# A change to a kernel

A Trainium2 kernel in Tile. Each change is traced through the code before it is run; then its result is given, and at the end why.

## The inputs

The reference program's inputs, by name, type and shape:

~~~text
x: float32 [4, 512, 256]
ctx_1024: float32 [4, 1024, 256]
mask_BxSxS2_bf1: bool [4, 512, 1024]
L0_xattn_w_sim: float32 [768]
L0_xattn_b_sim: float32 [1]
L0_xattn_W_qv: float32 [1024, 256]
L0_xattn_b_qv: float32 [256]
L0_ffn_gate_w: float32 [12, 256]
L0_ffn_expert_bias: float32 [12]
L0_ffn_w1: float32 [8, 512, 256]
L0_ffn_w2: float32 [8, 256, 512]
L1_xattn_Wq: float32 [256, 256]
L1_xattn_Wkv: float32 [256, 512]
L1_xattn_Wo: float32 [256, 256]
L1_ffn_Wg: float32 [256, 8]
L1_ffn_alpha: float32 [8]
L1_ffn_ln_w: float32 [8, 256]
L1_ffn_ln_b: float32 [8, 256]
L1_ffn_fc1_w: float32 [8, 256, 1024]
L1_ffn_fc1_b: float32 [8, 1024]
L1_ffn_fc2_w: float32 [8, 1024, 256]
L1_ffn_fc2_b: float32 [8, 256]
~~~

## The kernel

This version passes the check below. Parts that the changes do not touch are left out, as marked.

~~~python
from contextlib import ExitStack
import concourse.bass as bass
import concourse.tile as tile
from concourse import mybir
from concourse.masks import make_identity, make_upper_triangular
from concourse._compat import with_exitstack
F32 = mybir.dt.float32
BF16 = mybir.dt.bfloat16
I32 = mybir.dt.int32
U8 = mybir.dt.uint8
AF = mybir.ActivationFunctionType
ALU = mybir.AluOpType
AX = mybir.AxisListType
PSUM = bass.MemoryType.PSUM
P = 128
NB = 4
S = 512
NT = S // P
M = 1024
NJ = M // P
D = 256
NC = D // P
NH = 4
HD = 64
EX = 8
ET0 = 12
FF0 = 512
FF1 = 1024
EPS = 1e-5
REGION = NB * S
ROW = D + 2
TILES = NB * S * 2 // P + EX - 1
RING = 3
W1ROW = NC * FF1 + 2 * NC + FF1 // P
ATT_SCALE = 0.125
MASKED = 3.0e38
LEAST = -1.0e38
TAKEN = -3.0e38
AMONG = (2, 1, 1, 2, 0)
QUERIES = 0
AHEAD = (2, 2)
PIECES = (2, 1, 1, 2, 1, 3)
LEFT = 4 * sum(AHEAD) - sum(PIECES) - 2
GROUPS = ((28, 32), (35 - sum(AHEAD), 37 - sum(AHEAD)))
@with_exitstack
def two_layers(ctx: ExitStack, tc: tile.TileContext, io, out):
    nc = tc.nc
    const = ctx.enter_context(tc.tile_pool(name="const", bufs=1))
    res = ctx.enter_context(tc.tile_pool(name="res", bufs=1))
    k8 = ctx.enter_context(tc.tile_pool(name="k8", bufs=6))
    big = ctx.enter_context(tc.tile_pool(name="big", bufs=2))
    k4 = ctx.enter_context(tc.tile_pool(name="k4", bufs=12))
    sm = ctx.enter_context(tc.tile_pool(name="sm", bufs=4))
    ps_s = ctx.enter_context(tc.tile_pool(name="ps_s", bufs=2, space=PSUM))
    ps_t = ctx.enter_context(tc.tile_pool(name="ps_t", bufs=2, space=PSUM))
    ps_m = ctx.enter_context(tc.tile_pool(name="ps_m", bufs=2, space=PSUM))
    dram = ctx.enter_context(tc.tile_pool(name="dram", bufs=1, space=bass.MemoryType.DRAM))
    def t8(shape, name, dt=F32):
        return k8.tile(shape, dt, tag="k8", name=name)
    def t4(shape, name, dt=F32):
        return k4.tile(shape, dt, tag="k4", name=name)
    def tbig(name):
        return big.tile([P, NJ, S], F32, tag="big", name=name)
    def tsmall(shape, tag, dt=F32):
        return sm.tile(shape, dt, tag=tag, name=tag, bufs=2 if tag[:3] in ("rt_", "tp_", "tt_") else None)
    def score_ps(name):
        return ps_s.tile([P, 2, 512], F32, tag="s", name=name)
    def tr_ps(name):
        return ps_t.tile([P, 512], F32, tag="t", name=name)
    def mm_ps(name):
        return ps_m.tile([P, 512], F32, tag="m", name=name)
    ident = const.tile([P, P], F32, tag="ident", name="ident")
    make_identity(nc, ident)
    ones = const.tile([P, P], F32, tag="ones", name="ones")
    nc.gpsimd.memset(ones, 1.0)
    eps = const.tile([P, 1], F32, tag="eps", name="eps")
    nc.gpsimd.memset(eps, EPS)
    desc_i = const.tile([P, ET0], I32, tag="desc_i", name="desc_i")
    nc.gpsimd.iota(desc_i, [[-1, ET0]], base=ET0, channel_multiplier=0)
    desc = const.tile([P, ET0], F32, tag="desc", name="desc")
    nc.gpsimd.tensor_copy(desc, desc_i)
    before = const.tile([P, P], F32, tag="before", name="before")
    make_upper_triangular(nc, before, 1.0, diag=False)
    token_i = const.tile([P, NB * NT + 1], I32, tag="token_i", name="token_i")
    nc.gpsimd.iota(token_i, [[P, NB * NT + 1]], base=0, channel_multiplier=1)
    token = const.tile([P, NB * NT + 1], F32, tag="token", name="token")
    nc.gpsimd.tensor_copy(token, token_i)
    spare = token[:, NB * NT : NB * NT + 1]
    spare_neg = const.tile([P, 1], F32, tag="spare_neg", name="spare_neg")
    nc.gpsimd.tensor_scalar(spare_neg, spare, -1.0, None, ALU.mult)
    base_i = const.tile([P, ET0], I32, tag="base_i", name="base_i")
    nc.gpsimd.iota(base_i, [[REGION, ET0]], base=0, channel_multiplier=0)
    base = const.tile([P, ET0], F32, tag="base", name="base")
    nc.gpsimd.tensor_copy(base, base_i)
    tile_i = const.tile([P, TILES], I32, tag="tile_i", name="tile_i")
    nc.gpsimd.iota(tile_i, [[1, TILES]], base=0, channel_multiplier=0)
    tile_f = const.tile([P, TILES], F32, tag="tile_f", name="tile_f")
    nc.gpsimd.tensor_copy(tile_f, tile_i)
    rows = dram.tile([EX * REGION, ROW], F32, tag="rows", name="rows")
    ys = dram.tile([2 * NB * S, D], F32, tag="ys", name="ys")
    zeros = const.tile([P, ROW], F32, tag="zeros", name="zeros")
# ... lines 102 to 104 left out
    def after(a, b, why):
        info = mybir.DependencyInfo(mybir.DependencyClass.Sync, mybir.DependencyReason.DATA)
        tc.add_manual_dep(a.ins, b.ins.name, info, reason=why)
    def small(name, shape, src, queue=nc.sync):
        t = const.tile(shape, F32, tag=name, name=name)
        queue.dma_start(out=t, in_=src)
        return t
    nc.scalar.activation(const.tile([P, 1], F32, tag="root", name="root"), eps, AF.Sqrt, bias=eps)
# ... lines 113 to 115 left out
    def load_ctxn(b):
        t = t8([P, NJ, D], f"ctxn_{b}")
        nc.sync.dma_start(out=t, in_=io["ctx"][b].rearrange("(j p) d -> p j d", p=P))
        ctxn[b] = t
    def load_x(b):
        t = res.tile([P, NT, D], F32, tag=f"x{b}", name=f"x_{b}")
        nc.sync.dma_start(out=t, in_=io["x"][b].rearrange("(t p) d -> p t d", p=P))
        x.append(t)
    def load_ctxT(b):
        t = res.tile([P, NC, M], F32, tag=f"ctxT{b}", name=f"ctxT_{b}")
        ctxT.append(t)
        return nc.sync.dma_start(out=t, in_=io["ctxT"][b].rearrange("(c p) m -> p c m", p=P))
    load_x(0)
    wsim = small("wsim", [P, 3, NC], io["w_sim"], nc.scalar)
    bsim = small("bsim", [P, 1], io["b_sim"].partition_broadcast(P), nc.scalar)
    bqv = small("bqv", [P, D], io["b_qv"].partition_broadcast(P), nc.gpsimd)
    wsim_row = small("wsim_row", [P, D], io["w_sim_row"].partition_broadcast(P), nc.gpsimd)
    load_ctxT(0)
    load_x(1)
    load_ctxn(0)
    wqv = t8([P, 8, D], "wqv")
    nc.sync.dma_start(out=wqv, in_=io["W_qv"].rearrange("(k p) d -> p k d", p=P))
    load_ctxT(1)
    for b in range(2, NB):
        load_x(b)
        last_load = load_ctxT(b)
    gate_w = small("gate_w", [P, NC, ET0], io["gate_wT"].rearrange("(c p) e -> p c e", p=P))
    gate_b = small("gate_b", [ET0, 1], io["expert_bias"])
    wg = small("wg", [P, NC, EX], io["Wg"].rearrange("(c p) e -> p c e", p=P))
    alpha = small("alpha", [P, EX], io["alpha"].partition_broadcast(P))
    fc2b = small("fc2b", [EX, D], io["fc2_b"])
    wq = small("wq", [P, NC, D], io["Wq"].rearrange("(c p) n -> p c n", p=P))
    wkv = small("wkv", [P, NC, 2 * D], io["Wkv"].rearrange("(c p) n -> p c n", p=P))
    wo = small("wo", [P, NC, D], io["Wo"].rearrange("(c p) n -> p c n", p=P))
    fills = []
    for e in range(EX):
        i = nc.gpsimd.dma_start(
            out=rows[e * REGION : (e + 1) * REGION, :].rearrange("(p k) r -> p k r", p=P),
            in_=zeros.unsqueeze(1).to_broadcast([P, REGION // P, ROW]),
        )
        after(i, last_load, "the first loads go before")
        fills.append(i)
    ys_fill = nc.gpsimd.dma_start(
        out=ys[:, :].rearrange("(p k) d -> p k d", p=P),
        in_=zeros[:, 0:D].unsqueeze(1).to_broadcast([P, 2 * NB * S // P, D]),
    )
    after(ys_fill, last_load, "the first loads go before")
    last_norm = []
    def layernorm(src, name, behind=None):
        st = tsmall([P, NT, 6], "ln_st")
        mv = tsmall([P, NT, 2], "ln_mv")
        for t in range(NT):
            i = nc.vector.bn_stats(out=st[:, t, :], in_=src[:, t, :])
            if behind is not None:
                after(i, behind, "a transfer does not hold up what VectorE has to do before")
            nc.vector.bn_aggr(out=mv[:, t, :], in_=st[:, t, :])
        sd = tsmall([P, NT], "ln_sd")
        nc.scalar.activation(sd, mv[:, :, 1], AF.Sqrt, bias=eps)
        rs = tsmall([P, NT], "ln_rs")
        nc.vector.reciprocal(rs, sd)
        dst = t4([P, NT, D], name)
        for t in range(NT):
            i = nc.vector.tensor_scalar(
                dst[:, t, :], src[:, t, :], mv[:, t, 0:1], rs[:, t : t + 1], ALU.subtract, ALU.mult
            )
        last_norm.append(i)
        return dst
    def transposed(src, name):
        for c in range(NC):
            pt = tr_ps(f"{name}_{c}")
            for t in range(NT):
                nc.tensor.transpose(pt[:, bass.ts(t, P)], src[:, t, bass.ts(c, P)], ident)
            yield c, pt
    def to_sbuf(dst, src, name, only=None):
        for c, pt in transposed(src, name):
            if only is not None:
                L1.turned = only(dst[:, c, :], pt)
            elif c % 2 == 0:
                nc.vector.tensor_copy(dst[:, c, :], pt)
            else:
                nc.scalar.copy(dst[:, c, :], pt)
        return dst
    def softmax_exp(dst, src, scale, negmax):
        tot = tsmall([P, 1], "sx_tot")
        nc.scalar.activation(dst, src, AF.Exp, bias=negmax, scale=scale, accum_out=tot)
        rt = tsmall([P, 1], "sx_rt")
        nc.vector.reciprocal(rt, tot)
        nc.vector.tensor_scalar(dst, dst, rt, None, ALU.mult)
    def turn_probs(dst, p, t, name):
        for g in range(2):
            pt = tr_ps(f"{name}_{g}")
            for j in range(4):
                nc.tensor.transpose(pt[:, bass.ts(j, P)], p[:, bass.ts(4 * g + j, P)], ident)
            d = dst[:, 4 * g : 4 * g + 4, bass.ts(t, P)]
            s = pt.rearrange("p (j n) -> p j n", n=P)
            if g == 0:
                nc.vector.tensor_copy(d, s)
            else:
                nc.scalar.copy(d, s)
    def sim_norm(b, behind=None):
        return dict(b=b, xn=layernorm(x[b], f"xn0_{b}", behind))
    def sim_prep(st):
        b, xn = st["b"], st["xn"]
        eT = t4([P, NC, S], f"eT_{b}")
        qT = t4([P, NC, S], f"q0T_{b}")
        for c, pt in transposed(xn, f"eTp_{b}"):
            st["scaled"] = nc.vector.tensor_copy(eT[:, c, :], pt)
            scaled = nc.scalar.activation(
                qT[:, c, :], pt, AF.Identity, bias=wsim[:, 1, c : c + 1], scale=wsim[:, 2, c : c + 1]
            )
        i = nc.gpsimd.tensor_tensor(x[b], x[b], bqv.unsqueeze(1).to_broadcast([P, NT, D]), ALU.add)
        after(i, scaled, "not beside VectorE's copies")
        st.update(eT=eT, qT=qT, negmax=tsmall([P, NT], "s0_negmax"))
    def sim_rows(st):
        b, xn = st["b"], st["xn"]
        r = tsmall([P, NT], "s0_r")
        for t in range(NT):
            junk = t4([P, D], f"junk_{b}_{t}")
            nc.vector.tensor_tensor_reduce(
                junk, xn[:, t, :], wsim_row, 1.0, 0.0, ALU.mult, ALU.add, r[:, t : t + 1]
            )
        st["r"] = r
    def sim_scores(st, t):
        b = st["b"]
        sp = score_ps(f"s0_{b}_{t}")
        for c in range(NC):
            for h in range(2):
                nc.tensor.matmul(
                    sp[:, h, :], st["qT"][:, c, bass.ts(t, P)], ctxT[b][:, c, bass.ts(h, 512)],
                    start=(c == 0), stop=(c == NC - 1),
                )
        spf = sp.rearrange("p h n -> p (h n)")
        nm = st["negmax"][:, t : t + 1]
        nc.vector.tensor_reduce(nm, spf, AX.X, ALU.max, negate=True)
        p = t4([P, M], f"p0_{b}_{t}")
        softmax_exp(p, spf, 1.0, nm)
        return p
    def sim_finish(st):
# ... lines 254 to 257 left out
        nc.vector.tensor_reduce(m1, mx, AX.X, ALU.max)
        gp = tr_ps(f"g0_{b}")
        nc.tensor.transpose(gp[0:1, 0:P], m1, ident)
        g = tsmall([1, 1], "b0_g")
        nc.vector.tensor_reduce(g, gp[0:1, 0:P], AX.X, ALU.max, negate=True)
        hq = t4([P, NC, S], f"hqT_{b}")
        eh = t4([P, NC, S], f"ehT_{b}")
        def attend(c):
            op = mm_ps(f"hq_{b}_{c}")
            for j in range(NJ):
                nc.tensor.matmul(
                    op, ctxn[b][:, j, bass.ts(c, P)], aT[:, j, :], start=(j == 0), stop=(j == NJ - 1)
                )
            nc.scalar.copy(hq[:, c, :], op)
            st["attended"] = nc.vector.tensor_tensor(eh[:, c, :], op, eT[:, c, :], ALU.mult)
# ... lines 273 to 280 left out
        nc.scalar.activation(eb, mx, AF.Exp, bias=gb, accum_out=es)
# ... lines 282 to 291 left out
        hr = sm.tile([1, D], F32, tag="b0_hr", name=f"b0_hr_{b}", bufs=1)
        nc.vector.tensor_scalar(hr, hp[0:1, 0:D], rt, None, ALU.mult)
        ops = {}
        def products(t, k, last):
            if not last:
                ops[t] = mm_ps(f"hcq_{b}_{t}")[:, 0:D]
            op = ops[t]
            for c in range(NC):
                for i, (l, w) in enumerate(k):
                    nc.tensor.matmul(
                        op, l[:, c, bass.ts(t, P)], w(c), start=(not last and c == 0 and i == 0),
                        stop=(last and c == NC - 1),
                    )
# ... lines 305 to 313 left out
        weff = sm.tile([P, NC, D], F32, tag="weff", name=f"weff_{b}", bufs=1)
# ... lines 315 to 328 left out
        def scores(b, t):
            ps[b, t] = sim_scores(st[b], t)
        def turns(b, t):
            if t == 0:
                st[b]["aT"] = tbig(f"a0T_{b}")
            turn_probs(st[b]["aT"], ps.pop((b, t)), t, f"a0t_{b}_{t}")
        def step():
            if route is not None:
                next(route)
# ... lines 338 to 390 left out
    def ctx_room(k, shape, name):
        return res.tile(shape, F32, tag=f"ctxT{k}", name=name)
# ... lines 393 to 423 left out
        st.update(b=b, kT=kT, v=v, copied=copied)
        yield
    def mha_kvs(sts, bs):
        for b in bs:
            sts[b] = {}
            yield from mha_kv(b, sts[b])
    def mha_mask(b):
        mask = t4([P, NT, M], f"mask_{b}", U8)
        nc.gpsimd.dma_start(out=mask, in_=io["mask"][b].rearrange("(t p) m -> p t m", p=P))
        return mask
    def mha_bias(st, t):
        if t == 0:
            st["mbias"] = t8([P, NT, M], f"mbias_{st['b']}", BF16)
        return nc.vector.tensor_scalar(
            st["mbias"][:, t, :], st["mask"][:, t, :], 1.0, MASKED, ALU.subtract, ALU.mult
        )
    def mha_q(st):
        b = st["b"]
        xn = layernorm(x[b], f"xn2_{b}")
        nc.scalar.activation(const.tile([P, 1], F32, tag="exp", name="exp"), xn[:, 0, 0:1], AF.Exp)
        yield
        xT = t4([P, NC, S], f"xn2T_{b}")
        for c, pt in transposed(xn, f"xn2Tp_{b}"):
            if c == 0:
                st["turned"] = nc.vector.tensor_copy(xT[:, c, :], pt)
            else:
                nc.scalar.copy(xT[:, c, :], pt)
        yield
        st["qT"] = t4([P, NC, S], f"q2T_{b}")
        for n in range(NC):
            op = mm_ps(f"q_{b}_{n}")
            for c in range(NC):
                nc.tensor.matmul(
                    op, wq[:, c, bass.ts(n, P)], xT[:, c, :], start=(c == 0), stop=(c == NC - 1)
                )
            nc.scalar.copy(st["qT"][:, n, :], op)
        yield
    def mha_q_pieces(b, sts):
        st = sts[b]
        def behind(i):
            after(i, sts[b - 1]["unit"], "a piece to a unit")
# ... lines 465 to 472 left out
        sd = tsmall([P, NT], "ln_sd")
        nc.scalar.activation(sd, mv[:, :, 1], AF.Sqrt, bias=eps)
        rs = tsmall([P, NT], "ln_rs")
        behind(nc.vector.reciprocal(rs, sd))
        xn = t4([P, NT, D], f"xn2_{b}")
        for t in range(NT):
            nc.vector.tensor_scalar(
                xn[:, t, :], x[b][:, t, :], mv[:, t, 0:1], rs[:, t : t + 1], ALU.subtract, ALU.mult
            )
        yield
        xT = t4([P, NC, S], f"xn2T_{b}")
        for c, pt in transposed(xn, f"xn2Tp_{b}"):
            nc.vector.tensor_copy(xT[:, c, :], pt)
            yield
        st["qT"] = t4([P, NC, S], f"q2T_{b}")
        for n in range(NC):
            op = mm_ps(f"q_{b}_{n}")
            for c in range(NC):
                nc.tensor.matmul(
                    op, wq[:, c, bass.ts(n, P)], xT[:, c, :], start=(c == 0), stop=(c == NC - 1)
                )
            if n == 0:
                nc.vector.tensor_copy(st["qT"][:, n, :], op)
            else:
                nc.scalar.copy(st["qT"][:, n, :], op)
            yield
    def mha_scores(st, n, t):
        b = st["b"]
        sps = [score_ps(f"s2_{b}_{n}_{t}_{r}") for r in range(2)]
        for k in range(2):
            for r in range(2):
                at = slice(r * HD, r * HD + HD)
                nc.tensor.matmul(
                    sps[r][:, k, :], st["qT"][at, n, bass.ts(t, P)], st["kT"][at, n, bass.ts(k, 512)],
                    start=True, stop=True,
                )
        ps = []
        tot = sm.tile([P, 2], F32, tag="s2_tot", name=f"s2_tot_{b}_{n}_{t}", bufs=6)
        for r in range(2):
            p = t4([P, M], f"p2_{b}_{n}_{t}_{r}")
            nm = tsmall([P, 1], "s2_nm")
            nc.vector.tensor_tensor_reduce(
                p, sps[r].rearrange("p h n -> p (h n)"), st["mbias"][:, t, :],
                -ATT_SCALE, -ATT_SCALE * LEAST, ALU.add, ALU.min, nm,
            )
            nc.scalar.activation(p, p, AF.Exp, bias=nm, scale=-1.0, accum_out=tot[:, r : r + 1])
            ps.append(p)
        st["unit"] = nc.vector.reciprocal(tot, tot)
        return ps, tot
    def mha_turn(aT, p, name, ev):
        for g in range(2):
            pt = tr_ps(f"{name}_{g}")
            for j in range(4):
                nc.tensor.transpose(pt[:, bass.ts(j, P)], p[:, bass.ts(4 * g + j, P)], ident)
            d = aT[:, 512 * g : 512 * g + 512]
            if ev + g == 0:
                nc.vector.tensor_copy(d, pt)
            else:
                nc.scalar.copy(d, pt)
    def mha_turns(st, n, t, ps):
        b = st["b"]
        aT = tbig(f"a2T_{b}_{n}_{t}").rearrange("p (r k) s -> p r (k s)", r=2)
        for r, p in enumerate(ps):
            yield aT
            mha_turn(aT[:, r, :], p, f"a2t_{b}_{n}_{t}_{r}", r)
        yield
    def mha_values(st, n, t, aT, tot):
        b = st["b"]
        op2 = mm_ps(f"o_{b}_{n}_{t}")
        op = op2[:, 0:P]
        rs = sm.tile([P, 2, HD], F32, tag="s2_rs", name=f"s2_rs_{b}_{n}_{t}", bufs=3)
        nc.gpsimd.tensor_copy(rs, tot.unsqueeze(2).to_broadcast([P, 2, HD]))
        for j in range(NJ):
            for r in range(2):
                nc.tensor.matmul(
                    op[r * HD : r * HD + HD, :], st["v"][:, j, bass.ts(2 * n + r, HD)], aT[:, r, bass.ts(j, P)],
                    start=(j == 0), stop=(j == NJ - 1),
                )
        if n == 0:
            st["oT"] = sm.tile([P, NC, P], F32, tag="weff", name=f"oT_{b}_{t}", bufs=1)
        nc.tensor.transpose(op2[:, P : 2 * P], rs.rearrange("p r h -> p (r h)"), ident)
        rT = sm.tile([P, P], F32, tag="s2_rT", name=f"s2_rT_{b}_{n}_{t}", bufs=2)
        nc.scalar.copy(rT, op2[:, P : 2 * P])
        nc.vector.tensor_tensor(st["oT"][:, n, :], op, rT, ALU.mult)
    def mha_out(st, t):
        b = st["b"]
        op = mm_ps(f"wo_{b}_{t}")[:, 0:D]
        for c in range(NC):
            nc.tensor.matmul(op, st["oT"][:, c, :], wo[:, c, :], start=(c == 0), stop=(c == NC - 1))
        return nc.vector.tensor_tensor(x[b][:, t, :], op, x[b][:, t, :], ALU.add)
    def layer1_attention(sts):
        units = []
        for b in range(NB):
            units += [(b, t, n) for t in range(NT) for n in range(NC)]
        ps, aTs = {}, {}
        routes, queries = {}, None
        kvs = mha_kvs(sts, (NB - 1,))
        done = None
        for i in range(len(units) + 4):
            if i < len(units):
                b, t, n = units[i]
                ps[i] = mha_scores(sts[b], n, t)
                unit = sts[b]
                if i + 1 < len(units) and units[i + 1][0] > 0 and units[i + 1][2] == 0:
                    bias = mha_bias(sts[units[i + 1][0]], units[i + 1][1])
                    after(bias, done, "a piece to a unit")
                done = sts[b]["unit"]
            if i < 3:
                next(kvs)
            if 0 <= i - 2 < len(units):
                b, t, n = units[i - 2]
                turns = mha_turns(sts[b], n, t, ps[i - 2][0])
                aTs[i - 2] = next(turns)
# ... lines 586 to 615 left out
            if k == 0 and 0 <= b < NB:
                routes[b] = route_steps(L1, b)
                next(routes[b])
        scatter_pending(2, L1.normed)
        for n in PIECES:
            for _ in range(n):
                next(tiles, None)
            for route in routes.values():
                next(route, None)
            if len(L1.run) < NB:
                scatter_pending(2, L1.turned)
            if len(L1.run) == NB and L1.table is None:
                L1.table = tile_table(L1)
                scatter_pending(2, L1.tabled)
        for i in L1.biased:
            scatter_pending(2, i)
        for _ in range(LEFT):
            next(tiles)
        return slots, tiles
    def top2(lg, ne, pick):
        shape = [P, NT, ne]
        by_e = desc[:, ET0 - ne :].unsqueeze(1).to_broadcast(shape)
        def over(v):
            return v.unsqueeze(2).to_broadcast(shape)
        m = []
        l = lg
        for k in range(2):
            mk = tsmall([P, NT], f"tp_m{k}")
            nc.vector.tensor_reduce(mk, l, AX.X, ALU.max)
            o = pick[:, k]
            nc.vector.tensor_tensor(o, l, over(mk), ALU.is_equal)
            nc.vector.tensor_tensor(o, o, by_e, ALU.mult)
            at = tsmall([P, NT], f"tp_at{k}")
            nc.vector.tensor_reduce(at, o, AX.X, ALU.max)
            nc.vector.tensor_tensor(o, o, over(at), ALU.is_equal)
            m.append(mk)
            if k == 0:
                l = tsmall(shape, "tp_l")
                nc.vector.scalar_tensor_tensor(l, o, TAKEN, lg, ALU.mult, ALU.add)
        d = tsmall([P, NT], "tp_d")
        nc.vector.tensor_tensor(d, m[1], m[0], ALU.subtract)
        e = tsmall([P, NT], "tp_e")
        nc.scalar.activation(e, d, AF.Exp)
        den = tsmall([P, NT], "tp_den")
        nc.vector.tensor_scalar(den, e, 1.0, None, ALU.add)
        w = tsmall([P, 2, NT], "tp_w")
        nc.vector.reciprocal(w[:, 0], den)
        nc.vector.tensor_tensor(w[:, 1], e, w[:, 0], ALU.mult)
        return w
    class Layer:
        def __init__(self, n, ne, nf, w, bias):
            self.n, self.ne, self.nf, self.w, self.bias = n, ne, nf, w, bias
            self.run = []
            self.state = {}
            self.done = None
            self.table = None
            self.first = (0, 0, 0) if n == 0 else (0, 0, 1)
            self.spread = []
            self.held = const.tile([P, RING], F32, tag=f"held{n}", name=f"held{n}")
            for s, e in enumerate(self.first):
                nc.gpsimd.memset(self.held[:, s : s + 1], float(e))
    L0 = Layer(0, ET0, FF0 // P, gate_w, gate_b)
    L1 = Layer(1, EX, FF1 // P, wg, None)
    scatters, row_loads, y_stores = [], [], []
    pending = []
    def scatter_pending(n, behind=None):
        for f, k, t in pending[:n]:
            i = f(k, t)
            if behind is not None:
                after(i, behind, "a few scatters with each unit")
        del pending[:n]
    def route_norm(L, b):
        st = tsmall([P, NT, 6], "ln_st")
        mv = tsmall([P, NT, 2], "ln_mv")
        for t in range(NT):
            nc.vector.bn_stats(out=st[:, t, :], in_=x[b][:, t, :])
            nc.vector.bn_aggr(out=mv[:, t, :], in_=st[:, t, :])
        sd = tsmall([P, NT], "ln_sd")
        nc.scalar.activation(sd, mv[:, :, 1], AF.Sqrt, bias=eps)
        rs = tsmall([P, NT], "ln_rs")
        nc.vector.reciprocal(rs, sd)
# ... lines 697 to 699 left out
        else:
            xn = t4([P, NT, D], f"xn3_{b}")
            v2 = tsmall([P, NT], "rt_v2")
            nc.vector.tensor_tensor(v2, mv[:, :, 1], rs, ALU.mult)
            nc.vector.tensor_tensor(v2, v2, rs, ALU.mult)
            sd2 = tsmall([P, NT], "rt_sd2")
            nc.scalar.activation(sd2, v2, AF.Sqrt, bias=eps)
            rz = tsmall([P, NT], "rt_rz")
            nc.vector.reciprocal(rz, sd2)
# ... lines 709 to 712 left out
        for k in range(2):
            for t in range(NT):
                if L.n == 1:
                    nc.gpsimd.tensor_scalar(buf[:, k, t, 0:D], xn[:, t, :], rz[:, t : t + 1], None, ALU.mult)
                elif k == 1:
                    nc.gpsimd.tensor_copy(buf[:, 1, t, 0:D], xn[:, t, :])
            at = token[:, b * NT : (b + 1) * NT]
            if L.n == 0 and k == 1:
                nc.gpsimd.tensor_scalar(buf[:, k, :, D], at, float(NB * S), None, ALU.add)
            else:
                nc.gpsimd.tensor_copy(buf[:, k, :, D], at)
        L.state[b] = dict(xn=xn, buf=buf)
    def route_steps(L, b):
        ne = L.ne
        route_norm(L, b)
        yield
        if L.n == 1 and b + 1 < NB:
            yield
        only = nc.vector.tensor_copy if L.n == 1 and b + 1 == NB else None
        xT = to_sbuf(t4([P, NC, S], f"xn{L.n}rT_{b}"), L.state[b]["xn"], f"xn{L.n}rTp_{b}", only)
        yield
        lt_ps = mm_ps(f"lgT{L.n}_{b}")[0:ne, :]
        for c in range(NC):
            nc.tensor.matmul(lt_ps, L.w[:, c, :], xT[:, c, :], start=(c == 0), stop=(c == NC - 1))
        lt = t4([ET0, S], f"lgTs{L.n}_{b}")[0:ne, :]
        if L.bias is not None:
            nc.vector.tensor_scalar(lt, lt_ps, L.bias, None, ALU.add)
        else:
            nc.vector.tensor_copy(lt, lt_ps)
        yield
        lgp = mm_ps(f"lg{L.n}_{b}")[:, 0 : NT * ne].rearrange("p (t e) -> p t e", e=ne)
        for t in range(NT):
            nc.tensor.transpose(lgp[:, t, :], lt[:, bass.ts(t, P)], ident[0:ne, 0:ne])
        lg = tsmall([P, NT, ne], "rt_lg")
        nc.vector.tensor_copy(lg, lgp)
        st = L.state.pop(b)
        buf, xn = st["buf"], st["xn"]
        shape = [P, 2, NT, ne]
        pick = tsmall(shape, "rt_pick")
        w = top2(lg, ne, pick)
        cnt = tsmall([P, NT, ne], "rt_cnt")
        nc.vector.tensor_tensor(cnt, pick[:, 0], pick[:, 1], ALU.add)
        yield
        if L.n == 1 and b + 1 < NB:
            yield
        pp = mm_ps(f"pos{L.n}_{b}")
        at_ps = pp[:, 0 : NT * ne].rearrange("p (t e) -> p t e", e=ne)
        tot = pp[:, NT * ne : 2 * NT * ne].rearrange("p (t e) -> p t e", e=ne)
        nc.tensor.matmul(at_ps, before, cnt, start=True, stop=True)
        nc.tensor.matmul(tot, ones, cnt, start=True, stop=True)
        r = const.tile([P, NT + 1, ne], F32, tag=f"run{L.n}{b}", name=f"run{L.n}_{b}")
        nc.vector.tensor_copy(r[:, 0, :], L.run[b - 1] if b else base[:, 0:ne])
        for t in range(NT):
            nc.vector.tensor_tensor(r[:, t + 1, :], tot[:, t, :], r[:, t, :], ALU.add)
        L.run.append(r[:, NT, :])
        at = tsmall([P, NT, ne], "rt_atp")
        nc.vector.tensor_tensor(at, at_ps, r[:, 0:NT, :], ALU.add)
        tmp = tsmall(shape, "rt_tmp")
        nc.vector.tensor_tensor(tmp, pick, at.unsqueeze(1).to_broadcast(shape), ALU.mult)
        pos = tsmall([P, 2, NT], "rt_pos")
        nc.vector.tensor_reduce(pos, tmp, AX.X, ALU.add)
        pos_i = tsmall([P, 2, NT], "rt_posi", I32)
        L.placed = nc.vector.tensor_copy(pos_i, pos)
        wk = tsmall([P, 2, NT], "rt_wk")
        if L.n == 0:
            nc.vector.tensor_copy(buf[:, :, :, D + 1], w)
            nc.vector.tensor_reduce(wk, pick[:, :, :, EX:], AX.X, ALU.add)
            nc.vector.tensor_tensor(wk, wk, w, ALU.mult)
            wz = tsmall([P, NT], "rt_wz")
            nc.vector.tensor_tensor(wz, wk[:, 0], wk[:, 1], ALU.add)
        else:
            al = alpha.unsqueeze(1).unsqueeze(1).to_broadcast(shape)
            tmp2 = tsmall(shape, "rt_tmp2")
            nc.vector.tensor_tensor(tmp2, pick, al, ALU.mult)
            nc.vector.tensor_reduce(wk, tmp2, AX.X, ALU.add)
            nc.vector.tensor_tensor(wk, wk, w, ALU.mult)
            nc.vector.tensor_copy(buf[:, :, :, D + 1], wk)
        def scatter(k, t):
            i = nc.gpsimd.indirect_dma_start(
                out=rows[:, :],
                out_offset=bass.IndirectOffsetOnAxis(ap=pos_i[:, k, t : t + 1], axis=0),
                in_=buf[:, k, t, :], in_offset=None,
                bounds_check=EX * REGION - 1, oob_is_err=False,
# ... lines 796 to 800 left out
            tc.add_to_no_dep_group("rows", i.ins)
            scatters.append(i)
            if b == NB - 1:
                L.spread.append(i)
            return i
        pending.extend((scatter, k, t) for k in range(2) for t in range(NT))
        if L.n == 0:
            scatter_pending(len(pending))
        elif b + 1 == NB:
            scatter_pending(2)
        if L.n == 0:
            for t in range(NT):
                xs = x[b][:, t, :]
                i = nc.vector.scalar_tensor_tensor(xs, xn[:, t, :], wz[:, t : t + 1], xs, ALU.mult, ALU.add)
                after(i, L.placed, "the rows' places first")
            yield
            return
        nc.vector.tensor_tensor(pick, pick, wk.unsqueeze(3).to_broadcast(shape), ALU.mult)
        comb = tsmall([P, NT, EX], "rt_comb")
        nc.vector.tensor_tensor(comb, pick[:, 0], pick[:, 1], ALU.add)
        yield
        cp = tr_ps(f"cT_{b}")
        for k in range(NT):
            nc.tensor.transpose(cp[0:EX, bass.ts(k, P)], comb[:, k, :], ident)
        cT = t4([EX, S], f"combT_{b}")
        nc.scalar.copy(cT, cp[0:EX, :])
        yield
        L.biased = []
        for k in range(0, NT, 2):
            if k > 0 and b + 1 < NB:
                yield
            op = mm_ps(f"b2_{b}_{k}")
            for j in range(2):
                nc.tensor.matmul(
                    op[:, bass.ts(j, D)], cT[:, bass.ts(k + j, P)], fc2b, start=True, stop=True
                )
            xs = x[b][:, k : k + 2, :]
            L.biased.append(nc.vector.tensor_tensor(xs, op.rearrange("p (j d) -> p j d", d=D), xs, ALU.add))
        written.append(
            nc.sync.dma_start(out=flat[b * S : (b + 1) * S, :].rearrange("(t p) d -> p t d", p=P), in_=x[b])
        )
        yield
    def tile_table(L):
        lim = L.run[NB - 1][:, 0:EX]
        big_shape = [P, TILES, EX]
        n = tsmall([P, EX], "tt_n")
        i = nc.vector.tensor_tensor(n, lim, base[:, 0:EX], ALU.subtract)
        after(i, L.placed, "the rows' places first")
        if L.done is not None:
            nc.vector.tensor_tensor(n, n, L.done[:, 0:EX], ALU.subtract)
        nc.vector.tensor_scalar(n, n, float(P - 1), None, ALU.add)
        n_i = tsmall([P, EX], "tt_ni", I32)
        nc.vector.tensor_copy(n_i, n)
        nc.vector.tensor_scalar(n_i, n_i, 7, None, ALU.logical_shift_right)
# ... lines 855 to 858 left out
        for e in range(1, EX):
            nc.vector.tensor_tensor(c[:, e : e + 1], c[:, e - 1 : e], nt[:, e : e + 1], ALU.add)
        past = t4(big_shape, f"tt_past{L.n}")
        nc.vector.tensor_tensor(
            past, c.unsqueeze(1).to_broadcast(big_shape), tile_f.unsqueeze(2).to_broadcast(big_shape), ALU.is_le
        )
        ef = const.tile([P, TILES], F32, tag="tt_ef", name=f"tt_ef{L.n}")
# ... lines 866 to 869 left out
        if L.done is not None:
            nc.vector.tensor_tensor(step, step, L.done[:, 0:EX], ALU.subtract)
            nc.vector.tensor_tensor(step, step, L.done[:, 1:], ALU.add)
        tmp = t4(big_shape, f"tt_tmp{L.n}")
        nc.vector.tensor_tensor(tmp, past, step.unsqueeze(1).to_broadcast(big_shape), ALU.mult)
        off = const.tile([P, TILES], F32, tag="tt_off", name=f"tt_off{L.n}")
        nc.vector.tensor_reduce(off, tmp, AX.X, ALU.add)
# ... lines 877 to 879 left out
        tab = const.tile([P, 3, TILES], I32, tag="tab", name=f"tab{L.n}")
# ... lines 881 to 883 left out
        L.tabled = nc.vector.tensor_tensor(tab[:, 2, RING:], ef[:, RING:], ef[:, 0 : TILES - RING], ALU.not_equal)
# ... lines 885 to 888 left out
        after(i, L.placed, "the rows' places first")
        nc.vector.tensor_tensor(tmp, past, dl.unsqueeze(1).to_broadcast(big_shape), ALU.mult)
        left = const.tile([P, TILES], F32, tag="tt_left", name=f"tt_left{L.n}")
        nc.vector.tensor_reduce(left, tmp, AX.X, ALU.add)
        nc.vector.tensor_tensor(left, left, off, ALU.subtract)
        nc.vector.tensor_scalar(left, left, lim[:, 0:1], None, ALU.add)
        valid = const.tile([P, TILES], F32, tag="tt_valid", name=f"tt_valid{L.n}")
        nc.vector.tensor_scalar(valid, left, token[:, 0:1], None, ALU.is_gt)
        aside = const.tile([P, TILES], F32, tag="tt_aside", name=f"tt_aside{L.n}")
# ... lines 898 to 902 left out
        total = const.tile([1, 1], I32, tag="tt_total", name=f"tt_total{L.n}")
        nc.vector.tensor_copy(total, c[0:1, EX - 1 :])
        return tab, valid, aside, total
    def ring_slots(L, slots=None):
# ... lines 907 to 916 left out
        for s in range(RING):
            if s not in loaded:
                for part in range(2):
                    ring_load(L, slots[s], part, slice(L.first[s], L.first[s] + 1))
        return slots
    def slot1(s):
        w1 = res.tile([P, W1ROW], F32, tag=f"ctxT{s}", name=f"w1s_{s}")
        return w1, t8([P, FF1 // P * D], f"w2s_{s}")
    def ring_load(L, slot, part, e, **kw):
        src = io[f"w{part + 1}p{L.n}"][e].rearrange("a p f -> p (a f)")
        nc.sync.dma_start(out=slot[part], in_=src, **kw)
    class Tiles:
        def __init__(self, L, slots):
            self.n, self.nf, self.slots = L.n, L.nf, slots
            self.rts, self.tos, self.hTs, self.aTs, self.use = {}, {}, {}, {}, {}
        def slot(self, i):
            return self.use[i] if i in self.use else self.slots[i % RING]
    def tile_turn(T, i, name, valid, aside, behind=None):
        n, ff = T.n, T.nf * P
        w1 = T.slot(i)[0]
        to = sm.tile([P, 1], I32, tag="to", name=f"to{n}_{name}", bufs=6)
# ... lines 938 to 942 left out
        T.tos[i] = to
        pt = tr_ps(f"ht{n}_{name}")
        hT = t4([P, NC, P], f"hT{n}_{name}")
        for c in range(NC):
            nc.tensor.transpose(pt[:, bass.ts(c, P)], T.rts[i][:, bass.ts(c, P)], ident)
        if n == 0:
            L0.turned = nc.vector.tensor_copy(hT.rearrange("p c n -> p (c n)"), pt[:, 0:D])
        else:
            for c in range(NC):
                at = NC * ff + c
                nc.vector.tensor_scalar(
                    hT[:, c, :], pt[:, bass.ts(c, P)], w1[:, at : at + 1], w1[:, at + NC : at + NC + 1],
                    ALU.mult, ALU.add,
                )
        T.hTs[i] = hT
    def tile_up(T, i, name):
        n, nf = T.n, T.nf
# ... lines 960 to 983 left out
        n, nf = T.n, T.nf
# ... lines 985 to 1018 left out
    def moe(L, slots, side=iter(()), first=()):
        n = L.n
        T = Tiles(L, slots)
        tab, valid, aside, total = L.table or tile_table(L)
        regs = {}
        def reg(k, i, hi):
            return nc.values_load(
                tab[0:1, k, i : i + 1], engines=[mybir.EngineType.SP], min_val=0, max_val=hi,
                skip_runtime_bounds_check_because="the table is clamped to this range where it is made",
            )
        def load_rows(i):
            rt = t4([P, ROW], f"row{n}_{i}")
            ld = nc.sync.dma_start(out=rt, in_=rows[bass.ds(reg(1, i, EX * REGION - P), P), :])
            for sc in scatters:
                after(ld, sc, "a tile's rows come from any of them")
            row_loads.append(ld)
            T.rts[i] = rt
        def load_w(i, part):
            if part == 0:
                regs[i] = (reg(0, i, EX - 1), reg(2, i, 1))
            e, chg = regs[i]
            ring_load(L, slots[i % RING], part, bass.ds(e, 1), cond=chg, bounds_check="skip_entire_dma")
        def turn(i):
            tile_turn(T, i, i, valid[:, i : i + 1], aside[:, i : i + 1])
        def up(i):
            for _ in tile_up(T, i, i):
                pass
        def down(i):
            for _ in tile_down(T, i, i):
                pass
        def run(lo, hi, at=None):
            for i in range(lo, min(lo + 2, hi)):
                load_rows(i)
# ... lines 1052 to 1086 left out
        def rest(k):
            if k == len(GROUPS[n]):
                return
            lo = GROUPS[n][k]
            with tc.If(used[0] > lo):
                run(lo, GROUPS[n][k + 1] if k + 1 < len(GROUPS[n]) else TILES)
                rest(k + 1)
# ... lines 1094 to 1096 left out
    def slots_ahead():
        slots = {}
        for s in (0, 2):
            slots[s] = slot1(s)
            for part in range(2):
                ring_load(L1, slots[s], part, slice(L1.first[s], L1.first[s] + 1))
        return slots
    def load_ahead():
        L1.done = const.tile([P, EX + 1], F32, tag="done", name="done")
        nc.gpsimd.memset(L1.done, 0.0)
        rts, masks = [], []
        for e, k in enumerate(AHEAD):
            er = t4([P, k, ROW], f"row_ahead{e}")
            src = rows[e * REGION : e * REGION + k * P, :]
            ld = nc.sync.dma_start(out=er, in_=src.rearrange("(k p) r -> p k r", p=P))
            for sc in scatters:
                after(ld, sc, "a tile's rows come from any of them")
            row_loads.append(ld)
            d = L1.done[:, e : e + 1]
            nc.gpsimd.tensor_scalar(d, L1.run[-1][:, e : e + 1], float(-e * REGION), float(k * P), ALU.add, ALU.min)
            valid = const.tile([P, k], F32, tag=f"valid_ahead{e}", name=f"valid_ahead{e}")
            nc.gpsimd.tensor_scalar(valid, token[:, 0:k], d, None, ALU.is_lt)
            aside = const.tile([P, k], F32, tag=f"aside_ahead{e}", name=f"aside_ahead{e}")
# ... lines 1120 to 1124 left out
    def tiles_ahead(slots, rts, masks, behind):
        T = Tiles(L1, None)
# ... lines 1127 to 1129 left out
        def turn(j):
            T.use[j] = T.slots[which[j]]
            T.rts[j] = rts[j]
            tile_turn(T, j, names[j], *masks[j], behind)
        turn(0)
        yield
        for j in range(len(rts) + 1):
# ... lines 1137 to 1145 left out
            if j > 0:
                down = tile_down(T, j - 1, names[j - 1], L1.spread)
                next(down)
                yield
# ... lines 1150 to 1152 left out
    def layer0_experts(route):
        slots = ring_slots(L0)
        mask = mha_mask(0)
        def biases():
            for t in range(NT):
                after(mha_bias(sts[0], t), L0.turned, "a transfer does not hold up the tiles")
                yield
        sts = {}
# ... lines 1161 to 1165 left out
        for _ in kvs:
            pass
        sts[0]["mask"] = mask
        moe(L0, slots, biases())
        for _ in mha_kvs(sts, (2,)):
            pass
        for b in range(NB):
# ... lines 1173 to 1175 left out
            for k in range(2):
                at = (k * NB + b) * S
                ld = nc.sync.dma_start(out=y[:, k], in_=ys[at : at + S, :].rearrange("(t p) d -> p t d", p=P))
                for i in y_stores:
                    after(ld, i, "a token's rows come from any of them")
# ... lines 1181 to 1192 left out
    def layer1_experts(slots, tiles):
        moe(L1, ring_slots(L1, slots), first=tiles)
    with tc.manual_schedule(engines={mybir.EngineType.PE}):
        route = layer0_attention()
        with tc.manual_schedule(engines={mybir.EngineType.SP}):
            sts = layer0_experts(route)
        slots, tiles = layer1_attention(sts)
        with tc.manual_schedule(engines={mybir.EngineType.SP}):
            layer1_experts(slots, tiles)
def _layouts(i):
    import numpy as np
    def a(name):
        return np.asarray(i[name])
    def cols(v):
        v = v.reshape(*v.shape[:-1], v.shape[-1] // P, P)
        return np.moveaxis(v, -1, 0)
    def chunks(v):
        e, r, n = v.shape
        return v.reshape(e, r // P, P, n).transpose(0, 2, 1, 3).reshape(e, P, r // P * n)
    ctx = a("ctx_1024")
    return {
        "x": a("x"),
        "ctx": ctx,
        "ctxT": ctx.transpose(0, 2, 1),
        "mask": a("mask_BxSxS2_bf1").view(np.uint8),
        "w_sim": cols(a("L0_xattn_w_sim").reshape(3, D)),
        "b_sim": a("L0_xattn_b_sim"),
        "W_qv": a("L0_xattn_W_qv"),
        "b_qv": a("L0_xattn_b_qv"),
        "w_sim_row": a("L0_xattn_w_sim")[0:D],
        "gate_wT": a("L0_ffn_gate_w").T,
        "expert_bias": a("L0_ffn_expert_bias").reshape(ET0, 1),
        "w1p0": chunks(a("L0_ffn_w1").transpose(0, 2, 1)),
        "w2p0": chunks(a("L0_ffn_w2").transpose(0, 2, 1)),
        "Wq": a("L1_xattn_Wq"),
        "Wkv": a("L1_xattn_Wkv"),
        "Wo": a("L1_xattn_Wo"),
        "Wg": a("L1_ffn_Wg"),
        "alpha": a("L1_ffn_alpha"),
        "w1p1": np.concatenate(
            [
                chunks(a("L1_ffn_fc1_w")),
                chunks(a("L1_ffn_ln_w")[:, :, None]),
                chunks(a("L1_ffn_ln_b")[:, :, None]),
                chunks(a("L1_ffn_fc1_b")[:, :, None]),
            ],
            axis=2,
        ),
        "w2p1": chunks(a("L1_ffn_fc2_w")),
        "fc2_b": a("L1_ffn_fc2_b"),
    }
def kernel(**inputs):
# ... lines 1245 to 1247 left out
    nc = bacc.Bacc("TRN2", target_bir_lowering=False, num_devices=1)
    arrays, io = {}, {}
    for name, v in _layouts(inputs).items():
        v = np.ascontiguousarray(v)
        arrays[f"in_{name}"] = v
        io[name] = nc.dram_tensor(f"in_{name}", v.shape, mybir.dt.from_np(v.dtype), kind="ExternalInput").ap()
    out = nc.dram_tensor("out", (NB, S, D), F32, kind="ExternalOutput").ap()
    with tile.TileContext(nc) as tc:
        two_layers(tc, io, out)
    r = run_bass_kernel_spmd(nc, [arrays], core_ids=[0])
    return r.results[0]["out"]
~~~

## The check

Each version is built for the chip and then run in the instruction-level simulator with its race detector on. The run must end, and the outputs must be finite and agree with the reference within bounds. A version can fail by a data race, a semaphore race, a deadlock, NaN or inf, wrong values, a read of memory that it has not written, or a refusal by the build. The simulator fills memory that was never written with NaN and refuses most reads of bytes that still belong to an earlier tile. Tile gives a tile its slot at its first write; tiles of one tag take their slots in the order in which the code first writes them, while other ready work may be reordered; a deadlock over slots is found when the kernel is built. The race detector takes semaphore waits and drains, with what follows from them, as order. Queue order serves between TensorE's matmuls and transposes, except in the row-tile case below; on another engine it does not order a compute instruction's write after an earlier compute instruction's read, whatever the distance. It also counts as data races, when nothing orders them, two engines on one PSUM bank and 32-partition quadrant, reads included; two matmuls from different row tiles of one tiling mode into one bank and quadrant; and two Pool instructions in which different Q7 cores both read or both write the same 16 partitions, the cores being counted from each operand's start partition. A wait on an engine's compute instruction covers its earlier compute instructions. Most reads of SBUF or PSUM bytes last written under another tensor's name are refused, padding included.

## Change 1, to the kernel above

~~~diff
--- before.py
+++ after.py
@@ -30,6 +30,7 @@
 REGION = NB * S
 ROW = D + 2
 TILES = NB * S * 2 // P + EX - 1
+GROUP = 32
 RING = 3
 W1ROW = NC * FF1 + 2 * NC + FF1 // P
 ATT_SCALE = 0.125
@@ -139,11 +140,12 @@
     for b in range(2, NB):
         load_x(b)
         last_load = load_ctxT(b)
-    gate_w = small("gate_w", [P, NC, ET0], io["gate_wT"].rearrange("(c p) e -> p c e", p=P))
-    gate_b = small("gate_b", [ET0, 1], io["expert_bias"])
-    wg = small("wg", [P, NC, EX], io["Wg"].rearrange("(c p) e -> p c e", p=P))
+    gates = const.tile([P, NC, GROUP], F32, tag="gates", name="gates")
+    nc.gpsimd.memset(gates, 0.0)
+    for src, at, n in ((io["gate_wT"], 0, ET0), (io["Wg"], ET0, EX)):
+        nc.sync.dma_start(out=gates[:, :, at : at + n], in_=src.rearrange("(c p) e -> p c e", p=P))
+    gate_b = small("gate_b", [P, ET0], io["expert_bias"].partition_broadcast(P))
     alpha = small("alpha", [P, EX], io["alpha"].partition_broadcast(P))
-    fc2b = small("fc2b", [EX, D], io["fc2_b"])
     wq = small("wq", [P, NC, D], io["Wq"].rearrange("(c p) n -> p c n", p=P))
     wkv = small("wkv", [P, NC, 2 * D], io["Wkv"].rearrange("(c p) n -> p c n", p=P))
     wo = small("wo", [P, NC, D], io["Wo"].rearrange("(c p) n -> p c n", p=P))
@@ -564,6 +566,11 @@
         units = []
         for b in range(NB):
             units += [(b, t, n) for t in range(NT) for n in range(NC)]
+        L1.fc2b = const.tile([P, D], F32, tag="wsim_row", name="fc2b")
+        for t in range(NT):
+            nc.sync.dma_start(out=L1.fc2b[t * GROUP : t * GROUP + EX, :], in_=io["fc2_b"])
+        L1.comb = const.tile([P, NT, GROUP], F32, tag="bqv", name="comb")
+        nc.gpsimd.memset(L1.comb, 0.0)
         ps, aTs = {}, {}
         routes, queries = {}, None
         kvs = mha_kvs(sts, (NB - 1,))
@@ -663,8 +670,8 @@
         nc.vector.tensor_tensor(w[:, 1], e, w[:, 0], ALU.mult)
         return w
     class Layer:
-        def __init__(self, n, ne, nf, w, bias):
-            self.n, self.ne, self.nf, self.w, self.bias = n, ne, nf, w, bias
+        def __init__(self, n, ne, nf, at, bias):
+            self.n, self.ne, self.nf, self.at, self.bias = n, ne, nf, at, bias
             self.run = []
             self.state = {}
             self.done = None
@@ -674,8 +681,8 @@
             self.held = const.tile([P, RING], F32, tag=f"held{n}", name=f"held{n}")
             for s, e in enumerate(self.first):
                 nc.gpsimd.memset(self.held[:, s : s + 1], float(e))
-    L0 = Layer(0, ET0, FF0 // P, gate_w, gate_b)
-    L1 = Layer(1, EX, FF1 // P, wg, None)
+    L0 = Layer(0, ET0, FF0 // P, 0, gate_b)
+    L1 = Layer(1, EX, FF1 // P, ET0, None)
     scatters, row_loads, y_stores = [], [], []
     pending = []
     def scatter_pending(n, behind=None):
@@ -731,20 +738,24 @@
         only = nc.vector.tensor_copy if L.n == 1 and b + 1 == NB else None
         xT = to_sbuf(t4([P, NC, S], f"xn{L.n}rT_{b}"), L.state[b]["xn"], f"xn{L.n}rTp_{b}", only)
         yield
-        lt_ps = mm_ps(f"lgT{L.n}_{b}")[0:ne, :]
+        lt_ps = mm_ps(f"lgT{L.n}_{b}")[:, 0:P]
         for c in range(NC):
-            nc.tensor.matmul(lt_ps, L.w[:, c, :], xT[:, c, :], start=(c == 0), stop=(c == NC - 1))
-        lt = t4([ET0, S], f"lgTs{L.n}_{b}")[0:ne, :]
+            for t in range(NT):
+                nc.tensor.matmul(
+                    lt_ps[t * GROUP : t * GROUP + GROUP, :], gates[:, c, :], xT[:, c, bass.ts(t, P)],
+                    start=(c == 0), stop=(c == NC - 1),
+                )
+        lt = t4([P, P], f"lgTs{L.n}_{b}")
+        nc.vector.tensor_copy(lt, lt_ps)
+        yield
+        lgp = mm_ps(f"lg{L.n}_{b}")[:, 0:P]
+        nc.tensor.transpose(lgp, lt, ident)
+        lgp = lgp.rearrange("p (t e) -> p t e", e=GROUP)[:, :, L.at : L.at + ne]
+        lg = tsmall([P, NT, ne], "rt_lg")
         if L.bias is not None:
-            nc.vector.tensor_scalar(lt, lt_ps, L.bias, None, ALU.add)
+            nc.vector.tensor_tensor(lg, lgp, L.bias.unsqueeze(1).to_broadcast([P, NT, ne]), ALU.add)
         else:
-            nc.vector.tensor_copy(lt, lt_ps)
-        yield
-        lgp = mm_ps(f"lg{L.n}_{b}")[:, 0 : NT * ne].rearrange("p (t e) -> p t e", e=ne)
-        for t in range(NT):
-            nc.tensor.transpose(lgp[:, t, :], lt[:, bass.ts(t, P)], ident[0:ne, 0:ne])
-        lg = tsmall([P, NT, ne], "rt_lg")
-        nc.vector.tensor_copy(lg, lgp)
+            nc.vector.tensor_copy(lg, lgp)
         st = L.state.pop(b)
         buf, xn = st["buf"], st["xn"]
         shape = [P, 2, NT, ne]
@@ -816,14 +827,12 @@
             yield
             return
         nc.vector.tensor_tensor(pick, pick, wk.unsqueeze(3).to_broadcast(shape), ALU.mult)
-        comb = tsmall([P, NT, EX], "rt_comb")
-        nc.vector.tensor_tensor(comb, pick[:, 0], pick[:, 1], ALU.add)
-        yield
-        cp = tr_ps(f"cT_{b}")
-        for k in range(NT):
-            nc.tensor.transpose(cp[0:EX, bass.ts(k, P)], comb[:, k, :], ident)
-        cT = t4([EX, S], f"combT_{b}")
-        nc.scalar.copy(cT, cp[0:EX, :])
+        nc.vector.tensor_tensor(L.comb[:, :, 0:EX], pick[:, 0], pick[:, 1], ALU.add)
+        yield
+        cp = tr_ps(f"cT_{b}")[:, 0:P]
+        nc.tensor.transpose(cp, L.comb.rearrange("p t e -> p (t e)"), ident)
+        cT = t4([P, P], f"combT_{b}")
+        nc.scalar.copy(cT, cp)
         yield
         L.biased = []
         for k in range(0, NT, 2):
@@ -831,9 +840,8 @@
                 yield
             op = mm_ps(f"b2_{b}_{k}")
             for j in range(2):
-                nc.tensor.matmul(
-                    op[:, bass.ts(j, D)], cT[:, bass.ts(k + j, P)], fc2b, start=True, stop=True
-                )
+                at = slice((k + j) * GROUP, (k + j) * GROUP + EX)
+                nc.tensor.matmul(op[:, bass.ts(j, D)], cT[at, :], L.fc2b[at, :], start=True, stop=True)
             xs = x[b][:, k : k + 2, :]
             L.biased.append(nc.vector.tensor_tensor(xs, op.rearrange("p (j d) -> p j d", d=D), xs, ALU.add))
         written.append(
@@ -1221,7 +1229,7 @@
         "b_qv": a("L0_xattn_b_qv"),
         "w_sim_row": a("L0_xattn_w_sim")[0:D],
         "gate_wT": a("L0_ffn_gate_w").T,
-        "expert_bias": a("L0_ffn_expert_bias").reshape(ET0, 1),
+        "expert_bias": a("L0_ffn_expert_bias"),
         "w1p0": chunks(a("L0_ffn_w1").transpose(0, 2, 1)),
         "w2p0": chunks(a("L0_ffn_w2").transpose(0, 2, 1)),
         "Wq": a("L1_xattn_Wq"),
~~~

### Trace

1. The diff, hunk by hunk.
- `GROUP = 32`: a new constant, with NT·GROUP = 128.
- Loads: `gates` [P, 2, 32] is zeroed by GpSimd, then two DMAs fill columns 0:12 and 12:20. `gate_b` becomes [P, 12]. `gate_w`, `wg` and `fc2b` go.
- `layer1_attention`: `L1.fc2b` [P, 256] takes const tag `wsim_row` and gets four DMAs to partitions 32t..32t+7. `L1.comb` [P, 4, 32] takes const tag `bqv` and is zeroed by GpSimd.
- `Layer`: `w` becomes `at`, 0 for L0 and 12 for L1.
- Logits: eight matmuls go into `lt_ps[t*32 : t*32+32, :]` of one `ps_m` tile, followed by one copy, one full transpose into `lgp` and a strided read with the bias.
- Combine: VectorE writes `L.comb[:, :, 0:8]`, one transpose fills `cp` [P, 128], and ScalarE copies it to `cT` [P, 128].
- Bias matmuls: the operands become `cT[at, :]` and `L.fc2b[at, :]`, with outputs in `op[:, 0:256]` and `op[:, 256:512]`.
- `expert_bias` loses its reshape.

2. `gates`. Is every column written before the first read? `nc.gpsimd.memset(gates, 0.0)` covers all 2×32 columns. The two DMAs overlap the memset, a write after a write on one tile, which Tile tracks. They do not overlap each other, since 0:12 and 12:20 are disjoint. The matmul reads `gates[:, c, :]`, all 32 columns, and columns 20:32 hold zeros. The tile takes 256 B a partition, against 96 + 64 B removed, and the 1 KiB `fc2b` also goes. SBUF use does not grow.

3. `gate_b`. The array is now one-dimensional with 12 values, and `partition_broadcast(P)` gives [128, 12]. The read `L.bias.unsqueeze(1).to_broadcast([P, NT, ne])` has shape [128, 4, 12], matching `lg`. The instruction has one PSUM input, `lgp`, and one SBUF input. The Trainium skill, PSUM — Partial Sum Buffer, allows VectorE at most one tensor input from PSUM, and this instruction has exactly one.

4. Logit matmuls. For c = 0, t = 0..3 write partitions 0–31, 32–63, 64–95 and 96–127, columns 0:128, each with `start=True`. For c = 1 the same four accumulate. Does a later `start` clear an earlier group's written-bits? A start clears its bank on the quadrants that it writes. Each output has M = 32 and covers exactly one quadrant, so t = 1 leaves the bits of quadrant 0 alone, and so on up to t = 3. Both operands span 128 partitions from partition 0, so all eight matmuls share one row tile and differ only in column tile. Queue order therefore serves among them. All 128×128 values are written before `tensor_copy(lt, lt_ps)`.

5. Logit values. `lt[32t+e, q]` is the logit of column e for token t·128+q. After `transpose(lgp, lt, ident)`, `lgp[q, 32t+e]` holds it. The view `"p (t e) -> p t e"` with e = 32, sliced `L.at : L.at+ne`, gives columns 0:12 for L0 and 12:20 for L1. That is the old `lg`, with the bias added after the transpose instead of before. The number of `yield`s in this stretch is unchanged, so the callers' `next` counts still fit.

6. Tag reuse. `wsim_row` and `bqv` are [P, 256] F32, 1 KiB each. `L1.fc2b` needs 1 KiB and `L1.comb` 512 B, so both fit. The pool has `bufs=1`, so each new tile waits for the release of the old one. The printed readers are `sim_rows` for `wsim_row` and `sim_prep` for `bqv`, both in layer 0 and before `layer1_attention`. Other readers may sit in left-out lines of `sim_finish` and `layer0_attention`, which also belong to layer 0. Neither release depends on layer 1 work, so no slot cycle shows.

7. Are old bytes read under the new names? `L1.fc2b` is written on partitions 0–7, 32–39, 64–71 and 96–103. The reads `L.fc2b[at, :]` with `at = slice((k+j)*32, (k+j)*32+8)` hit exactly those partitions. `L1.comb` is zeroed in full, so the transpose of all 128 columns reads only bytes written as `comb`. Batch b+1 rewrites `L.comb[:, :, 0:EX]` after the transpose of batch b has read it. That is a VectorE write after a TensorE read on one tile, a dependency that Tile records. Since `comb` is now shared, a write for b+1 traced before the transpose for b would give wrong values. The pacing of the routes is partly left out, so that cannot be settled here.

8. `cT`. `cT[32t+e, q]` equals `comb[q, t, e]`, and the copy writes all of [128, 128]. The product `cT[at, :].T @ fc2b[at, :]` sums over 8 experts for tile k+j, which is the intended value. Both operands start on the same partition, a multiple of 32.

9. Bias matmuls, by hand. `op = mm_ps(...)` is [128, 512] F32, 2 KiB a partition, one bank.
- k = 0, j = 0: operands on partitions 0–7, output `op[:, 0:256]`, partitions 0–127.
- k = 0, j = 1: operands on partitions 32–39, output `op[:, 256:512]`, partitions 0–127, same bank.
- k = 2, j = 0: operands on partitions 64–71, new `op`, columns 0:256.
- k = 2, j = 1: operands on partitions 96–103, columns 256:512, same bank as j = 0.

The Trainium skill, TensorE: Matmul & The Clock Gate, takes the row position of a tile from the partition where the operands start. The pair for k = 0 is thus at rows 0 and 32, and the pair for k = 2 at rows 64 and 96. Both matmuls of a pair have K = 8 and M = 128, so they share a tiling mode. Before the change both read `cT[:, ...]` and `fc2b` from partition 0, one row tile.

10. Is the pair ordered? The two matmuls are traced back to back in `for j in range(2)`, on TensorE, into all four quadrants of one bank. Their columns are disjoint. The Trainium skill, PSUM — Partial Sum Buffer, states that different row tiles cannot use one bank at the same time, that software must synchronise them, and that a collision goes by bank and quadrant, not by address. Under Tile two TensorE instructions get queue order only. The check does not accept queue order across row tiles, and it counts this pairing as a data race. No `after(...)` joins the two, and the VectorE add comes behind both. Nothing orders them.

11. Comparison with the passing row-tiled matmuls. In `mha_scores` the operands start at partitions 0 and 64, and each r writes its own tile `sps[r]`, so the banks differ. In `mha_values` the two groups share a row tile and differ in output partitions. Neither has the form found in step 9.

12. Weighing. Steps 2 to 6 and 8 close on printed lines. Step 7 leaves one possible value fault that depends on left-out pacing, and it would show only in the final comparison. A build refusal of the operands at partition 96 would come earlier, but 0, 32, 64 and 96 are all legal tile positions. The fault of steps 9 and 10 holds on every schedule. It is first met in layer 1 routing of batch 0, at `b2_0_0`, where row tiles 0 and 32 write one bank. The forecast is a data race, a PSUM bank conflict between two matmuls from different row tiles.

Verdict before the run: it fails with a data race (chance of passing: 6 in 100).

### Result

The version failed with a data race.

~~~text
PsumBankConflict: PSUM bank conflict (core 0): PE WRITE(b2_0_0_4986) and the earlier PE WRITE(b2_0_0_4986) both use PSUM bank 7, partitions 0-31, and nothing orders them: the earlier instruction is PE instruction #1706 and engine PE is only synchronized with PE instructions through #1688. PSUM collision: two Tensor Engine matmuls from different row tiles (stationary operands at SBUF partitions 0 and 32, tiling mode 32x128) write the same PSUM bank quadrant (partitions 0-127 and 0-127) without ordering. The PE array runs different row tiles of one tiling mode concurrently; on trn2 this is NRT error 1004 (PSUM_COLLISION) at 4 or more fp32 columns per matmul and silently wrong sums at 1-2 columns.
Prior Instruction I-4987 :  PE Matmult wait:S[DVE_49]>=789 out=[dt.float32@b2_0_0_4986_set:[[512, 128], [1, 256]]] in=[dt.float32@fc2b_3506_set:[[256, 8], [1, 256]], dt.float32@combT_0_4904_set:[[128, 8], [1, 128]]] start_tensor_calc=True stop_tensor_calc=True tile_size=(32, 128) tile_position=(0, 0) 
Current Instruction I-4988 :  PE Matmult out=[dt.float32@b2_0_0_4986_set+256:[[512, 128], [1, 256]]] in=[dt.float32@fc2b_3506_set+8192:[[256, 8], [1, 256]], dt.float32@combT_0_4904_set+4096:[[128, 8], [1, 128]]] start_tensor_calc=True stop_tensor_calc=True tile_size=(32, 128) tile_position=(32, 0)  update:S[PE_49]+=2
~~~

## Trying a fix

Steps 9 and 10 found this fault: I-4987 and I-4988 are the j = 0 and j = 1 matmuls of `b2_0_0`, at row tiles 0 and 32, both in bank 7. Each row tile needs its own PSUM tile and its own add.

~~~diff
--- before.py
+++ after.py
@@ -839,10 +839,11 @@
             if k > 0 and b + 1 < NB:
                 yield
-            op = mm_ps(f"b2_{b}_{k}")
             for j in range(2):
+                op = mm_ps(f"b2_{b}_{k + j}")[:, 0:D]
                 at = slice((k + j) * GROUP, (k + j) * GROUP + EX)
-                nc.tensor.matmul(op[:, bass.ts(j, D)], cT[at, :], L.fc2b[at, :], start=True, stop=True)
-            xs = x[b][:, k : k + 2, :]
-            L.biased.append(nc.vector.tensor_tensor(xs, op.rearrange("p (j d) -> p j d", d=D), xs, ALU.add))
+                nc.tensor.matmul(op, cT[at, :], L.fc2b[at, :], start=True, stop=True)
+                xs = x[b][:, k + j, :]
+                i = nc.vector.tensor_tensor(xs, op, xs, ALU.add)
+            L.biased.append(i)
         written.append(
             nc.sync.dma_start(out=flat[b * S : (b + 1) * S, :].rearrange("(t p) d -> p t d", p=P), in_=x[b])
~~~

Two live tiles never share a bank, and a reused slot waits for the add that read it, so no two row tiles meet unordered. Each add directly follows its matmul, so one free slot of tag `m` suffices. `L.biased` keeps two entries and the `yield`s stay. The remaining risks are the left-out pacing around shared `L.comb` and a slot cycle with a left-out holder of tag `m`; both look unlikely. Chance of passing: 85 in 100.

The patched version passed the check.

The run confirms that separate PSUM tiles with separate adds remove the race, and that no slot deadlock or wrong value follows in the simulator; the patched version was not run on a chip. It cures the fault and keeps the change whole. "Each row tile needs its own PSUM tile" is too strong: a wait between the matmuls would also serve. Given up is the single 512-column add for each pair. No other printed place needs mending.

## Why change 1 failed

The rule comes from the PSUM page that step 10 names: different row tiles must not use one bank at once, disjoint columns do not help, and software must synchronise them. Before the change both operands of each pair started at partition 0, so the pair was one row tile and queue order served.

A chip would be harmed too: that page reports error 1004 for such pairs at four or more fp32 columns, and these write 256 (not run on a chip).

The trace in hindsight. The forecast was right, and steps 9 and 10 decided it. One sentence overstates: step 12 says that steps 2 to 6 close on printed lines, while step 6 itself leans on left-out ones for other readers of `wsim_row` and `bqv`.

The first build succeeded, so there was no slot deadlock and no refusal of operands at partition 96. Step 7's possible second fault, the shared `L.comb`, rested on left-out pacing and was still open when the first run stopped at the race. The patched version keeps the shared `L.comb`, the reused tags and the `gates` and logit changes of steps 2 to 5, and it passed with outputs within bounds. The suspected value fault therefore did not show in the simulator.

To carry over. When a change moves matmul operands to different start partitions (0, 32, 64, 96), check whether matmuls that are now in different row tiles still write one PSUM bank and quadrant with no wait to order them. Disjoint columns and queue order do not separate them if they share a tiling mode.
